# Edge-message phase (`wide`): third gather buffer, six-block loop unrolling, and index loads split from the other block loads

A Trainium2 kernel in raw Bass, reviewed for correctness before it was run.

## The reference

~~~python
import numpy as np
import jax
import jax.numpy as jnp
def _softmax(x, axis=-1):
    return jax.nn.softmax(x, axis=axis)
def _gelu(x):
    return jax.nn.gelu(x, approximate=True)
def _silu(x):
    return jax.nn.silu(x)
def _sigmoid(x):
    return jax.nn.sigmoid(x)
def _layernorm(x, axis=-1, eps=1e-05):
    m = jnp.mean(x, axis=axis, keepdims=True)
    v = jnp.var(x, axis=axis, keepdims=True)
    return (x - m) / jnp.sqrt(v + eps)
def _scatter_add(tgt, idx, src, axis=0):
    return tgt.at[idx].add(src)
def _segment_sum(src, seg, n):
    return jax.ops.segment_sum(src, seg, n)
kernel_name = 'mk_gnn_resnorm_d4_gnn_r8_47b7a5'
def setup_inputs(seed: int=0):
    np.random.seed(seed)
    _w = jnp.asarray
    def _rec_inputs():
        import jax
        import jax.numpy as jnp
        _gk = jax.random.key(seed)
        x = -0.0005121 + 1.001 * jax.random.normal(jax.random.fold_in(_gk, 1), (12500, 64), jnp.float32)
        _s = jax.random.randint(jax.random.fold_in(_gk, 2), (200000,), 0, 12500, jnp.int32)
        _d = jax.random.randint(jax.random.fold_in(_gk, 3), (200000,), 0, 12500, jnp.int32)
        _loop = jnp.arange(12500, dtype=jnp.int32)
        src = jnp.concatenate([_s, _d, _loop])
        dst = jnp.concatenate([_d, _s, _loop])
        _o = jnp.argsort(dst, stable=True)
        src = src[_o]
        dst = dst[_o]
        edge_attr_32 = 0.000216709 + 1.00012 * jax.random.normal(jax.random.fold_in(_gk, 12), (412500, 32), jnp.float32)
        edge_type_64 = jax.random.randint(jax.random.fold_in(_gk, 14), (412500,), 0, 64, jnp.int32)
        edge_weight1 = jax.random.uniform(jax.random.fold_in(_gk, 15), (412500, 1), jnp.float32, 0.0, 0.999998)
        return (x, src, dst, edge_attr_32, edge_type_64, edge_weight1)
    x, src, dst, edge_attr_32, edge_type_64, edge_weight1 = _rec_inputs()
    def _L0_gnn_setup():
        import jax, jax.numpy as jnp
        import numpy as np
        N_NODES = 6250
        N_EDGES = 200000
        IN_F = 64
        OUT_F = 64
        NUM_RELS = 64
        NUM_BASES = 64
        BN_EPS = 1e-05
        key = jax.random.key(seed)
        ks = jax.random.split(key, 12)
        node_feats = jax.random.normal(ks[0], (N_NODES, IN_F), dtype=jnp.float32)
        src = jax.random.randint(ks[1], (N_EDGES,), 0, N_NODES, dtype=jnp.int32)
        dst = jax.random.randint(ks[2], (N_EDGES,), 0, N_NODES, dtype=jnp.int32)
        etype = jax.random.randint(ks[3], (N_EDGES,), 0, NUM_RELS, dtype=jnp.int32)
        norm = jax.random.uniform(ks[4], (N_EDGES, 1), dtype=jnp.float32)
        basis = jax.random.normal(ks[5], (NUM_BASES, IN_F, OUT_F), dtype=jnp.float32) * (1.0 / np.sqrt(IN_F))
        comp = jax.random.normal(ks[6], (NUM_RELS, NUM_BASES), dtype=jnp.float32) * (1.0 / np.sqrt(NUM_BASES))
        bias = jnp.zeros((OUT_F,), dtype=jnp.float32)
        res_w = jax.random.normal(ks[7], (OUT_F, IN_F), dtype=jnp.float32) * (1.0 / np.sqrt(IN_F))
        res_b = jnp.zeros((OUT_F,), dtype=jnp.float32)
        gamma = jnp.ones((OUT_F,), dtype=jnp.float32)
        beta = jnp.zeros((OUT_F,), dtype=jnp.float32)
        return {'node_feats': node_feats, 'src': src, 'dst': dst, 'etype': etype, 'norm': norm, 'basis': basis, 'comp': comp, 'bias': bias, 'res_w': res_w, 'res_b': res_b, 'gamma': gamma, 'beta': beta}
    _L0_gnn_all = _L0_gnn_setup()
    _L0_gnn_in = {k: v for k, v in _L0_gnn_all.items() if k in ('basis', 'comp', 'bias', 'res_w', 'res_b', 'gamma', 'beta')}
    del _L0_gnn_all
    def _L1_gnn_setup():
        import jax, jax.numpy as jnp
        import numpy as np
        from jax.ops import segment_sum
        N_NODES = 12500
        N_EDGES = 200000
        IN_CH, HIDDEN, OUT_CH = (64, 128, 64)
        def _gcn_prep(edge_index, n_nodes):
            loops = jnp.arange(n_nodes, dtype=edge_index.dtype)
            src = jnp.concatenate([edge_index[0], loops])
            dst = jnp.concatenate([edge_index[1], loops])
            deg = segment_sum(jnp.ones_like(dst, dtype=jnp.float32), dst, num_segments=n_nodes)
            dinv = jax.lax.rsqrt(jnp.maximum(deg, 1.0))
            norm = dinv[src] * dinv[dst]
            return (src, dst, norm)
        def _gcn_conv(h, W, b, src, dst, norm, n_nodes):
            m = h @ W
            agg = segment_sum(m[src] * norm[:, None], dst, num_segments=n_nodes)
            return agg + b
        key = jax.random.key(seed)
        ks = jax.random.split(key, 6)
        x = jax.random.normal(ks[0], (N_NODES, IN_CH), dtype=jnp.float32)
        edge_index = jax.random.randint(ks[1], (2, N_EDGES), 0, N_NODES, dtype=jnp.int32)
        W1 = jax.random.normal(ks[2], (IN_CH, HIDDEN), dtype=jnp.float32) * (1.0 / np.sqrt(IN_CH))
        b1 = jnp.zeros((HIDDEN,), dtype=jnp.float32)
        W2 = jax.random.normal(ks[3], (HIDDEN, OUT_CH), dtype=jnp.float32) * (1.0 / np.sqrt(HIDDEN))
        b2 = jnp.zeros((OUT_CH,), dtype=jnp.float32)
        return {'x': x, 'edge_index': edge_index, 'W1': W1, 'b1': b1, 'W2': W2, 'b2': b2}
    _L1_gnn_all = _L1_gnn_setup()
    _L1_gnn_in = {k: v for k, v in _L1_gnn_all.items() if k in ('W1', 'b1', 'W2', 'b2')}
    del _L1_gnn_all
    def _L2_gnn_setup():
        import jax, jax.numpy as jnp
        import numpy as np
        N_NODES = 6250
        N_EDGES = 100000
        D_NODE = 64
        D_EDGE = 32
        D_HID = 128
        def _mlp(x, W1, b1, W2, b2):
            return jax.nn.relu(x @ W1 + b1) @ W2 + b2
        key = jax.random.key(seed)
        ks = jax.random.split(key, 12)
        inp = {'nodes': jax.random.normal(ks[0], (N_NODES, D_NODE), dtype=jnp.float32), 'row': jax.random.randint(ks[1], (N_EDGES,), 0, N_NODES, dtype=jnp.int32), 'col': jax.random.randint(ks[2], (N_EDGES,), 0, N_NODES, dtype=jnp.int32), 'edge_features': jax.random.normal(ks[3], (N_EDGES, D_EDGE), dtype=jnp.float32)}
        d_in_msg = 2 * D_NODE + D_EDGE
        inp['mW1'] = jax.random.normal(ks[4], (d_in_msg, D_HID), dtype=jnp.float32) / np.sqrt(d_in_msg)
        inp['mb1'] = jnp.zeros((D_HID,), dtype=jnp.float32)
        inp['mW2'] = jax.random.normal(ks[5], (D_HID, D_NODE), dtype=jnp.float32) / np.sqrt(D_HID)
        inp['mb2'] = jnp.zeros((D_NODE,), dtype=jnp.float32)
        d_in_upd = 2 * D_NODE
        inp['uW1'] = jax.random.normal(ks[6], (d_in_upd, D_HID), dtype=jnp.float32) / np.sqrt(d_in_upd)
        inp['ub1'] = jnp.zeros((D_HID,), dtype=jnp.float32)
        inp['uW2'] = jax.random.normal(ks[7], (D_HID, D_NODE), dtype=jnp.float32) / np.sqrt(D_HID)
        inp['ub2'] = jnp.zeros((D_NODE,), dtype=jnp.float32)
        return inp
    _L2_gnn_all = _L2_gnn_setup()
    _L2_gnn_in = {k: v for k, v in _L2_gnn_all.items() if k in ('mW1', 'mb1', 'mW2', 'mb2', 'uW1', 'ub1', 'uW2', 'ub2')}
    del _L2_gnn_all
    def _L3_gnn_setup():
        import jax, jax.numpy as jnp
        import numpy as np
        N_NODES = 12500
        key = jax.random.key(seed)
        k1, k2 = jax.random.split(key)
        x = jax.random.normal(k1, (N_NODES, 64), dtype=jnp.float32)
        edge_index = jax.random.randint(k2, (2, 156250), 0, N_NODES, dtype=jnp.int64)
        return {'x': x, 'edge_index': edge_index}
    _L3_gnn_all = _L3_gnn_setup()
    _L3_gnn_in = {k: v for k, v in _L3_gnn_all.items() if k in ()}
    del _L3_gnn_all
    return {'x': x, 'src': src, 'dst': dst, 'edge_attr_32': edge_attr_32, 'edge_type_64': edge_type_64, 'edge_weight1': edge_weight1, 'L0_gnn_basis': _L0_gnn_in['basis'], 'L0_gnn_comp': _L0_gnn_in['comp'], 'L0_gnn_bias': _L0_gnn_in['bias'], 'L0_gnn_res_w': _L0_gnn_in['res_w'], 'L0_gnn_res_b': _L0_gnn_in['res_b'], 'L0_gnn_gamma': _L0_gnn_in['gamma'], 'L0_gnn_beta': _L0_gnn_in['beta'], 'L1_gnn_W1': _L1_gnn_in['W1'], 'L1_gnn_b1': _L1_gnn_in['b1'], 'L1_gnn_W2': _L1_gnn_in['W2'], 'L1_gnn_b2': _L1_gnn_in['b2'], 'L2_gnn_mW1': _L2_gnn_in['mW1'], 'L2_gnn_mb1': _L2_gnn_in['mb1'], 'L2_gnn_mW2': _L2_gnn_in['mW2'], 'L2_gnn_mb2': _L2_gnn_in['mb2'], 'L2_gnn_uW1': _L2_gnn_in['uW1'], 'L2_gnn_ub1': _L2_gnn_in['ub1'], 'L2_gnn_uW2': _L2_gnn_in['uW2'], 'L2_gnn_ub2': _L2_gnn_in['ub2']}
def reference(x, src, dst, edge_attr_32, edge_type_64, edge_weight1, L0_gnn_basis, L0_gnn_comp, L0_gnn_bias, L0_gnn_res_w, L0_gnn_res_b, L0_gnn_gamma, L0_gnn_beta, L1_gnn_W1, L1_gnn_b1, L1_gnn_W2, L1_gnn_b2, L2_gnn_mW1, L2_gnn_mb1, L2_gnn_mW2, L2_gnn_mb2, L2_gnn_uW1, L2_gnn_ub1, L2_gnn_uW2, L2_gnn_ub2):
    import jax
    import jax.numpy as jnp
    def _L0_gnn_ref(node_feats, src, dst, etype, norm, basis, comp, bias, res_w, res_b, gamma, beta):
        import jax, jax.numpy as jnp
        import numpy as np
        N_NODES = 6250
        N_EDGES = 200000
        IN_F = 64
        OUT_F = 64
        NUM_RELS = 64
        NUM_BASES = 64
        BN_EPS = 1e-05
        N = node_feats.shape[0]
        R = comp.shape[0]
        W = jnp.einsum('rb,bio->rio', comp, basis)
        msg = node_feats[src] * norm
        seg = etype.astype(jnp.int32) * N + dst
        s = jax.ops.segment_sum(msg, seg, num_segments=R * N)
        s = s.reshape(R, N, -1)
        h = jnp.einsum('rni,rio->no', s, W) + bias
        h = jax.nn.relu(h)
        res = jax.nn.relu(node_feats @ res_w.T + res_b)
        y = h + res
        mean = jnp.mean(y, axis=0)
        var = jnp.var(y, axis=0)
        return (y - mean) * jax.lax.rsqrt(var + BN_EPS) * gamma + beta
    def _L1_gnn_ref(x, edge_index, W1, b1, W2, b2):
        import jax, jax.numpy as jnp
        import numpy as np
        from jax.ops import segment_sum
        N_NODES = 12500
        N_EDGES = 200000
        IN_CH, HIDDEN, OUT_CH = (64, 128, 64)
        def _gcn_prep(edge_index, n_nodes):
            loops = jnp.arange(n_nodes, dtype=edge_index.dtype)
            src = jnp.concatenate([edge_index[0], loops])
            dst = jnp.concatenate([edge_index[1], loops])
            deg = segment_sum(jnp.ones_like(dst, dtype=jnp.float32), dst, num_segments=n_nodes)
            dinv = jax.lax.rsqrt(jnp.maximum(deg, 1.0))
            norm = dinv[src] * dinv[dst]
            return (src, dst, norm)
        def _gcn_conv(h, W, b, src, dst, norm, n_nodes):
            m = h @ W
            agg = segment_sum(m[src] * norm[:, None], dst, num_segments=n_nodes)
            return agg + b
        n = x.shape[0]
        src, dst, norm = _gcn_prep(edge_index, n)
        h1 = jax.nn.relu(_gcn_conv(x, W1, b1, src, dst, norm, n))
        h2 = _gcn_conv(h1, W2, b2, src, dst, norm, n)
        return h2
    def _L2_gnn_ref(nodes, row, col, edge_features, mW1, mb1, mW2, mb2, uW1, ub1, uW2, ub2):
        import jax, jax.numpy as jnp
        import numpy as np
        N_NODES = 6250
        N_EDGES = 100000
        D_NODE = 64
        D_EDGE = 32
        D_HID = 128
        def _mlp(x, W1, b1, W2, b2):
            return jax.nn.relu(x @ W1 + b1) @ W2 + b2
        msg_in = jnp.concatenate([nodes[row], nodes[col], edge_features], axis=-1)
        messages = _mlp(msg_in, mW1, mb1, mW2, mb2)
        aggregated = jax.ops.segment_sum(messages, col, num_segments=nodes.shape[0])
        upd_in = jnp.concatenate([nodes, aggregated], axis=-1)
        return _mlp(upd_in, uW1, ub1, uW2, ub2)
    def _L3_gnn_ref(x, edge_index):
        import jax, jax.numpy as jnp
        import numpy as np
        N_NODES = 12500
        col = edge_index[1]
        messages = x[col]
        out = jax.ops.segment_sum(messages, col, num_segments=x.shape[0])
        return out
    edge_index = jnp.stack([src, dst])
    x = _layernorm(x + _L0_gnn_ref(x, src, dst, edge_type_64, edge_weight1, L0_gnn_basis, L0_gnn_comp, L0_gnn_bias, L0_gnn_res_w, L0_gnn_res_b, L0_gnn_gamma, L0_gnn_beta), axis=-1)
    x = _layernorm(x + _L1_gnn_ref(x, edge_index, L1_gnn_W1, L1_gnn_b1, L1_gnn_W2, L1_gnn_b2), axis=-1)
    x = _layernorm(x + _L2_gnn_ref(x, src, dst, edge_attr_32, L2_gnn_mW1, L2_gnn_mb1, L2_gnn_mW2, L2_gnn_mb2, L2_gnn_uW1, L2_gnn_ub1, L2_gnn_uW2, L2_gnn_ub2), axis=-1)
    x = _layernorm(x + _L3_gnn_ref(x, edge_index), axis=-1)
    return x
_drawn_inputs = setup_inputs
def setup_inputs(seed=0):
    import zlib
    import numpy as np
    out = dict(_drawn_inputs(seed))
    spreads = {'L0_gnn_bias': (0.0, 0.8),
     'L0_gnn_res_b': (0.0, 0.733),
     'L0_gnn_gamma': (1.0, 0.2),
     'L0_gnn_beta': (0.0, 0.1),
     'L1_gnn_b1': (0.0, 0.1),
     'L1_gnn_b2': (0.0, 0.1),
     'L2_gnn_mb1': (0.0, 0.1),
     'L2_gnn_mb2': (0.0, 0.1),
     'L2_gnn_ub1': (0.0, 0.8),
     'L2_gnn_ub2': (0.0, 0.791)}
    factors = {}
    for name, (base, spread) in spreads.items():
        noise = np.random.default_rng([zlib.crc32(name.encode()), seed]).standard_normal(out[name].shape)
        drawn = base * np.exp(spread * noise) if base else spread * noise
        out[name] = jnp.asarray(drawn.astype(out[name].dtype))
    for name, factor in factors.items():
        out[name] = (out[name] * factor).astype(out[name].dtype)
    return out
~~~

## The kernel before

This version passed the check below.

Parts that the change does not touch are left out, as marked.

~~~python
import numpy as np
import concourse.bass as bass
from concourse import mybir
from contextlib import ExitStack
F32 = mybir.dt.float32
I32 = mybir.dt.int32
BF16 = mybir.dt.bfloat16
ALU = mybir.AluOpType
ACT = mybir.ActivationFunctionType
AX = mybir.AxisListType
N = 12500
E = 412500
P = 128
NT = 98
NP = NT * P
LAST = N - (NT - 1) * P
K = 24
KB = 26
EB = K * P
NB = 135
NR = 64
NQ = K // 4
ACCW = NP + P
NPAD = NB * EB - E
KL = -(-E // P) - (NB - 1) * K
FAR = 1 << 20
NCH = NB * K
MW = 4 * K + 1
KA = 25
NA = -(-E // (P * KA))
LA = -(-E // P) - (NA - 1) * KA
NPA = NA * KA * P - E
NCA = NA * KA
MA = 5 * KA + 1
W = 5
D = KA * W
HD = NT // 2 * D
GN = 4
GC = KA // GN
GM = KA - (GN - 1) * GC
TR = -(-KA // 3)
RS = GM * ((W + 1) * NT + P)
PC_N = 7
GRP = [(g * 4, min(4, NT - g * 4)) for g in range((NT + 3) // 4)]
EPS = 1e-5
def build(nc, x, xT, meta, metaA, dstp, d0, d0s, jrow, half, dstr, wgt, efT, base, basa, ident, iota, basis, compT, l0v, res_wT,
          W1, l1b1, W2, l1b2, mW1, mb1, mW2, mb2, uW1, ub1, uW2, ub2, out):
    ctx = ExitStack()
    with ctx:
        def sb(name, shape, dt=F32):
            return ctx.enter_context(nc.sbuf_tensor(name, shape, dt))
        def dram(name, shape, dt=F32):
            return nc.dram_tensor(name, shape, dt).ap()
        Yd = dram("Yd", (NP, NR * 64))
        Td = dram("Td", (NP, 64))
        Ud = dram("Ud", (NP, 64))
        Pd = dram("Pd", (NP, P))
        Qd = dram("Qd", (NP + P, P))
        Ad = dram("Ad", (NP + P, P))
# ... lines 60 to 66 left out
        X = sb("X", [P, NT * 64])
        Z = sb("Z", [P, NT * 65])
# ... lines 69 to 82 left out
        G = [big[:, j * KB * P:(j + 1) * KB * P] for j in range(2)]
        OH = [big[:, (j + 2) * KB * P:(j + 3) * KB * P] for j in range(2)]
        mt = [sb(f"mt{j}", [P, MA], I32) for j in range(2)]
        ix = [sb(f"ix{j}", [P, KA], I32) for j in range(2)]
        rel = [sb(f"rel{j}", [P, K]) for j in range(2)]
        PT_ = ctx.enter_context(nc.psum_tensor("ps", [P, 4096], F32))
        PS = [PT_[:, 512 * i:512 * (i + 1)] for i in range(8)]
# ... lines 90 to 97 left out
        stored = ctx.enter_context(nc.semaphore("stored"))
        DENSE = {}
        def phase(names, body):
            again = [n for n in names if n in DENSE]
            if again:
                with nc.Block() as block:
                    @block.sync
                    def _(e):
                        for n in again:
                            e.sem_clear(DENSE[n])
            DENSE.update({n: ctx.enter_context(nc.semaphore(n)) for n in names if n not in DENSE})
            with ExitStack() as s:
                body(DENSE, s.enter_context(nc.Block()), s)
        used = []
        GENERAL = ["sa", "sb", "st", "sv", "su", "sn", "sz", "sl", "sq", "sr", "sx", "sw", "sk"]
        def edge_phase(names, body, *swdge):
            own = {n: ctx.enter_context(nc.semaphore(f"p{len(used)}_{n}")) for n in ("sg", "sh", "sc") + swdge}
            used.append(own)
            phase(GENERAL + names, lambda sm, block, s: body(sm | own, block, s))
        def blocks(e, turn, count, between=None):
            turn(0, 0, 0)
            if between:
                between()
            with e.Fori(0, count // 2, 1) as i:
                turn(2 * i + 1, 1, i)
                turn(2 * i + 2, 0, i + 1)
        def short_blocks(e, turn, count):
            turn(0, 0, 0)
            with e.Fori(0, count // 2 - 1, 1) as i:
                turn(2 * i + 1, 1, i)
                turn(2 * i + 2, 0, i + 1)
            turn(count - 2, 1, count // 2 - 1)
            turn(count - 1, 0, count // 2)
        def at(b, n):
            return type(b) is int and b == n
        def reg(e, v):
            return v if type(v) is int else e.snap(v)
        def chain(eng, sem):
            n = [0]
            def link(ins):
                n[0] += 1
                ins.then_inc(sem, 1)
                eng.wait_ge(sem, n[0])
            return link
        def vec(i, n=64):
            return vb[:, i * 128:i * 128 + n]
        V_BIAS, V_RESB, V_GAM, V_BET, V_B1, V_B2, V_MB1, V_MB2, V_UB2 = range(9)
        def ytab(sm, block, s):
            def loc(name, shape, dt=F32):
                return s.enter_context(nc.sbuf_tensor(name, shape, dt))
# ... lines 148 to 152 left out
            R = [loc(f"R{q}", [P, 4096], BF16) for q in range(3)]
# ... lines 154 to 164 left out
            H = 2048
            LO, HI = slice(0, 64), slice(64, P)
# ... lines 167 to 175 left out
            def _(e):
# ... lines 177 to 191 left out
                e.wait_ge(sm["l"], 16 * len(loads))
                e.sem_inc(sm["go"], 1)
                e.dma_start(di, dstp).then_inc(sm["d"], 16)
                e.dma_start(d0i, d0.to_broadcast([P, NCA + 1])).then_inc(sm["d"], 16)
# ... lines 196 to 238 left out
            def _(e):
# ... lines 240 to 248 left out
                for t in range(NT):
                    e.wait_ge(sm["sp"], 7 * (t // 4 + 1))
                    q, a = (t // 4) % 2, slice((t % 4) * P, (t % 4 + 1) * P)
                    for c in range(8):
                        if t:
                            e.wait_ge(sm["cv" if c % 2 == 0 else "ca"], 4 * (t - 1) + c // 2 + 1)
                        o = slice(c * 512, (c + 1) * 512)
                        nc.tensor.matmul(PS[c][:, :], xA[q][:, a], R[0][:, o], start=True, stop=False)
# ... lines 257 to 323 left out
        def typed_pass(sm, block, s):
            table = Yd.rearrange("n (r o) -> (n r) o", o=64)
            def loc(name, shape, dt=F32):
                return s.enter_context(nc.sbuf_tensor(name, shape, dt))
            gv = [big[:, KA * 65 * j:KA * 65 * (j + 1)].rearrange("p (k f) -> p k f", f=65) for j in range(2)]
            o0, o1 = KA * 130, KA * 130 + KA * P
            oh = big[:, o0:o1].rearrange("p (k n) -> p k n", n=P)
# ... lines 331 to 339 left out
            TL = -(-LA // 3)
            chunks = [slice(GC * g, GC * (g + 1) if g < GN - 1 else KA) for g in range(GN)]
            def copied(b, t):
                return 3 * b + t // 3 + 1
# ... lines 344 to 346 left out
            trip = [PT_[:, 1024 + 1536 * q:2560 + 1536 * q].rearrange("p (s x) -> p s x", s=3)[:, :, 0:W * NT].rearrange(
                "p s (d c) -> p c s d", c=NT) for q in range(2)]
            wgt_ = [mt[j][:, MA - KA:MA].bitcast(F32) for j in range(2)]
            def two(v):
                return v.rearrange("p (s k) -> p s k", k=KA)
            def sync(e):
                def load(b, j):
                    e.dma_start(mt[j][:, :], metaA[b]).then_inc(sm[f"m{j}"], 16)
                def store(b, j, i):
                    if at(b, NA - 1):
                        e.wait_ge(sm[f"av{(TL - 1) % 3}"], copied(b, TL - 1))
                    else:
                        e.wait_ge(sm[f"av{(TR - 1) % 3}"], reg(e, copied(b, TR - 1)))
                    e.dma_start(Aj[j][i], aj[j]).then_inc(sm[f"o{j}"], 16)
                def turn(b, j, i):
                    if type(b) is not int or b + 2 < NA:
                        b = reg(e, b)
                        e.wait_ge(sm["pw"], reg(e, b + 1))
                        load(b + 2, j)
                    store(b, j, i)
                load(0, 0)
                load(1, 1)
                short_blocks(e, turn, NA)
                for j in range(2):
                    e.wait_ge(sm[f"m{j}"], 16 * (NA // 2 + 1 - j))
                    e.wait_ge(sm[f"o{j}"], 16 * (NA // 2 + 2 - j))
            def gpsimd(e):
                def turn(b, j, i):
                    if not at(b, 0):
                        e.wait_ge(sm["pe"], reg(e, b))
                    e.wait_ge(sm["ix"], reg(e, b + 1))
                    e.sem_inc(sm["pool"], 1)
                    for k in range(LA if at(b, NA - 1) else KA):
                        e.indirect_dma_start(
                            gv[j][:, k, 0:64], None, table,
                            bass.IndirectOffsetOnAxis(ap=ix[j][:, k:k + 1], axis=0)).then_inc(sm[f"g{j}"], 16)
                short_blocks(e, turn, NA)
            def vector(e):
                for h in range(4):
# ... lines 386 to 390 left out
                for j in range(2):
                    nc.vector.memset(gv[j][:, :, 64:65], 1.0).then_inc(sm["io"], 1)
                def prep(b, j, loaded, n):
                    e.wait_ge(sm[f"m{j}"], loaded)
                    nc.vector.scalar_tensor_tensor(out=ix[j][:, :], in0=mt[j][:, 0:KA], scalar=float(NR),
                                                   in1=mt[j][:, KA:2 * KA], op0=ALU.mult, op1=ALU.add).then_inc(sm["ix"], 1)
                    nc.vector.tensor_scalar(cl[j][:, 0:KA], mt[j][:, 0:KA], 7, None, ALU.logical_shift_right)
                    nc.vector.tensor_scalar(cl[j][:, KA:2 * KA], mt[j][:, 0:KA], P - 1, None, ALU.bitwise_and)
                    nc.vector.tensor_tensor(vw[j][:, 0:KA], mt[j][:, 2 * KA:3 * KA], mt[j][:, 3 * KA:4 * KA], ALU.subtract)
                    nc.vector.tensor_tensor(vw[j][:, KA:2 * KA], mt[j][:, 3 * KA + 1:4 * KA + 1], mt[j][:, 2 * KA:3 * KA],
                                            ALU.subtract)
                    nc.vector.tensor_tensor(rl[j][:, :], mt[j][:, 2 * KA:3 * KA], mt[j][:, 3 * KA:3 * KA + 1].to_broadcast([P, KA]),
                                            ALU.subtract).then_inc(sm["pr"], 1)
                    e.wait_ge(sm["pr"], n)
# ... lines 405 to 421 left out
                def turn(b, j, i):
                    first, last, b = at(b, 0), at(b, NA - 1), reg(e, b)
                    n, c0, c1, c2 = reg(e, b + 1), reg(e, 3 * b), reg(e, 3 * b + 1), reg(e, 3 * b + 2)
                    kn = LA if last else KA
                    if not first:
                        e.wait_ge(sm["cm0"], c0)
# ... lines 428 to 431 left out
                    if not last:
                        prep(b + 1, 1 - j, 16 * (i + 1 + j), reg(e, b + 2))
                    e.wait_ge(sm["cm0"], c1)
                    group(j, 1, n)
# ... lines 436 to 445 left out
                    e.wait_ge(sm[f"g{j}"], 16 * KA * i + 16 * kn)
                    nc.vector.tensor_tensor(gv[j][:, 0:kn, 0:64], gv[j][:, 0:kn, 0:64], bc_f(pw[j][:, 0:kn], kn, 64),
                                            ALU.mult).then_inc(sm["mul"], 1)
                e.wait_ge(sm["io"], 8)
                prep(0, 0, 16, 1)
                weight(0)
                short_blocks(e, turn, NA)
                e.wait_ge(sm["pe"], NA + 1)
                add(NA - 1, 0)
            def tensor(e):
                e.sem_inc(sm["pe"], 1)
                def turn(b, j, i):
                    first, last, b = at(b, 0), at(b, NA - 1), reg(e, b)
                    n, done = reg(e, b + 1), [reg(e, 3 * b + h) for h in range(4)]
                    for k in range(LA if last else KA):
                        g, t = min(k // GC, GN - 1), k // 3
                        c = k - GC * g
# ... lines 463 to 469 left out
                        nc.tensor.matmul(PS[q][:, 0:W * NT], olo[r][:, c, :], one[r][:, c, :], start=True, stop=False)
                        pr, pc = (r, c - 1) if c else (1 - r, GC - 1 if g else GM - 1)
                        mm = nc.tensor.matmul(PS[q][:, 0:NT], olo[pr][:, pc, :], oex[pr][:, pc, :], start=False, stop=True)
                        if k % 3 == 2 or k == (LA if last else KA) - 1:
                            mm.then_inc(sm[f"cm{t % 3}"], 1)
                    e.wait_ge(sm["mul"], n)
                    kn = LA if last else KA
                    for k in range(kn):
                        mm = nc.tensor.matmul(ag[j], gv[j][:, k, :], oh[:, k, :], start=(k == 0), stop=(k == kn - 1))
                    mm.then_inc(sm["pe"], 1)
                short_blocks(e, turn, NA)
            def scalar(e):
                e.sem_inc(sm["o0"], 16)
                e.sem_inc(sm["o1"], 16)
                def turn(b, j, i):
                    done = [reg(e, 3 * b + h) for h in (1, 2, 3)]
                    e.wait_ge(sm[f"o{j}"], 16 * i + 16)
                    for t in range(TL if at(b, NA - 1) else TR):
                        e.wait_ge(sm[f"cm{t % 3}"], done[t // 3])
                        m = min(3, KA - 3 * t)
                        nc.scalar.activation(aw[j][:, :, 3 * t:3 * t + m, :], trip[(j + t) % 2][:, :, 0:m, :],
                                             ACT.Copy).then_inc(sm[f"av{t % 3}"], 1)
                short_blocks(e, turn, NA)
            choose(sm, block, {"sync": sync, "gpsimd": gpsimd, "vector": vector, "tensor": tensor, "scalar": scalar},
                   general(sm, table, True, False))
        def conv(table, tag, stores):
            def body(sm, block, s):
                wz = big[:, 0:NT * 96].bitcast(BF16).rearrange("p (t f) -> p t f", f=192)
                HB = HD + P - D
                b0 = NT * 96 + HB // 2
                buf = [big[:, NT * 96:b0].bitcast(BF16),
                       s.enter_context(nc.sbuf_tensor(f"cb{tag}0", [P, HB], BF16))[:, :],
                       s.enter_context(nc.sbuf_tensor(f"cb{tag}1", [P, HB], BF16))[:, :],
                       Z[:, 0:HB // 2].bitcast(BF16)]
                rest = [s.enter_context(nc.sbuf_tensor(f"cr{tag}{j}", [P, PT * 64], F32))[:, :].rearrange("p (t f) -> p t f", f=64)
                        for j in range(2)]
                tt = [s.enter_context(nc.sbuf_tensor(f"ct{tag}{j}", [P, 64], F32)) for j in range(2)]
                tp = [s.enter_context(nc.sbuf_tensor(f"cp{tag}{j}", [P, 192], BF16)) for j in range(2)]
                sel = [s.enter_context(nc.sbuf_tensor(f"cs{tag}{j}", [P, D], BF16)) for j in range(2)]
# ... lines 509 to 617 left out
        def general(sm, table, typed, wide, stores=0):
            F = P if wide else 65 if typed else 64
            FG = P if wide else 64
            L = 11 if wide else 9
# ... lines 622 to 655 left out
            def gpsimd(e):
# ... lines 657 to 661 left out
                def f(b, k, c):
                    e.wait_ge(sm["sb"], c + 1)
                    e.sem_inc(sm["sq"], 1)
                    e.indirect_dma_start(msg[:, 0:FG], None, table,
                                         bass.IndirectOffsetOnAxis(ap=iS, axis=0)).then_inc(sm["sg"], 16)
                    e.indirect_dma_start(cur, None, Ad, bass.IndirectOffsetOnAxis(ap=iD, axis=0)).then_inc(sm["sh"], 16)
                    if wide:
                        e.indirect_dma_start(Qg, None, Qd, bass.IndirectOffsetOnAxis(ap=iD, axis=0)).then_inc(sm["si"], 16)
                    e.wait_ge(sm["sn"], c + 1)
                    e.sem_inc(sm["sq"], 1)
                    e.indirect_dma_start(Ad, bass.IndirectOffsetOnAxis(ap=iO, axis=0), new, None).then_inc(sm["sc"], 16)
                    e.wait_ge(sm["sc"], c * 16 + 16)
                    e.sem_inc(sm["sk"], 1)
# ... lines 675 to 745 left out
        PT = 14
        NPC = NT // PT
        PC = [slice(p * PT, (p + 1) * PT) for p in range(NPC)]
        def ln_vector(e, link, sm, src, d, sq, pre=None):
            def step(p):
                if p < NPC:
                    if pre:
# ... lines 753 to 760 left out
                if p == NPC:
                    nc.vector.tensor_scalar(st2[:, :], st2[:, :], 1.0 / 64, EPS, ALU.mult, ALU.add).then_inc(sm["v"], 1)
            return step
        def ln_scalar(e, sm, d, sq, p):
            e.wait_ge(sm["ld"], p + 1)
# ... lines 766 to 769 left out
        def dense0(sm, block, s):
# ... lines 771 to 778 left out
            NG = len(GRP)
# ... lines 780 to 814 left out
            def _(e):
# ... lines 816 to 836 left out
                nc.vector.scalar_tensor_tensor(out=sft, in0=mean, scalar=scl, in1=bet, op0=ALU.mult,
                                               op1=ALU.add).then_inc(sm["ss"], 1)
                step = ln_vector(e, link, sm, z3, d3, sq3)
                for g, (t0, n) in enumerate(GRP):
                    e.wait_ge(sm["at2"], g + 1)
# ... lines 842 to 845 left out
                    for p in range(NPC):
                        if g == at(p):
                            e.wait_ge(sm["zx"], g + 1)
                            step(p)
                step(NPC)
                nc.vector.tensor_scalar(dg1, deg[:, :], 1.0, 1.0, ALU.add, ALU.max).then_inc(sm["dg"], 1)
                e.wait_ge(sm["dg"], 2)
# ... lines 853 to 913 left out
        def dense1(sm, block, s):
            hT = [OH[1][:, 512 * q:512 * q + 512] for q in range(2)]
            d2 = OH[0][:, 0:NT]
            NG = len(GRP)
# ... lines 918 to 922 left out
            def _(e):
# ... lines 924 to 927 left out
                for g, (t0, n) in enumerate(GRP):
                    if g % 2 and g < NG - 1:
                        continue
                    a = 0 if g == 0 else GRP[g - 1 if g % 2 == 0 else g][0]
                    e.wait_ge(sm["z"], g + 1)
                    e.dma_start(Ud[a * P:(t0 + n) * P, :].rearrange("(t p) f -> p t f", p=P),
# ... lines 934 to 987 left out
        def dense1b(sm, block, s):
# ... lines 989 to 991 left out
            NG = len(GRP)
            @block.sync
            def _(e):
# ... lines 995 to 998 left out
                for g, (t0, n) in enumerate(GRP):
                    e.wait_ge(sm["ep"], g + 1)
                    e.dma_start(Pd[t0 * P:(t0 + n) * P, :].rearrange("(t p) f -> p t f", p=P),
                                pq[g % 3][:, 0:n, 0:128]).then_inc(sm[f"o{g % 3}"], 16)
                    e.wait_ge(sm["eq"], g + 1)
# ... lines 1004 to 1042 left out
            def _(e):
# ... lines 1044 to 1053 left out
                def pre(p):
                    link(nc.vector.tensor_tensor(z3[:, PC[p], :], z3[:, PC[p], :], x3[:, PC[p], :], ALU.add))
                step = ln_vector(e, link, sm, z3, z3, sq3, pre)
                for p in range(NPC + 1):
                    step(p)
                e.wait_ge(sm["r"], 1)
                link(nc.vector.reciprocal(st2[:, :], st2[:, :]))
# ... lines 1061 to 1085 left out
                    nc.scalar.activation(xT2[g % 2][0:64, 0:n * P], PS[g % 2][0:64, 0:n * P], ACT.Copy).then_inc(sm["xc"], 1)
                xcopy(0)
                for g, (t0, n) in enumerate(GRP):
                    if g + 1 < NG:
                        xcopy(g + 1)
                    e.wait_ge(sm["pp"], 2 * g + 1)
                    if g >= 3:
                        e.wait_ge(sm[f"o{g % 3}"], 32 * (g // 3))
                    b = PS[2 + g % 2][:, 0:n * P].rearrange("p (t f) -> p t f", f=P)
                    nc.scalar.activation(pq[g % 3][:, 0:n, 0:128], b, ACT.Copy).then_inc(sm["ep"], 1)
        def wide(sm, block, s):
            HR, ST = 96, 3
            C = K // ST
            HK, NH, SW = K // 2, K * P // 2, C * P
            oh = [OH[j][:, 0:K * P // 2].bitcast(BF16).rearrange("p (k n) -> p k n", n=P) for j in range(2)]
            gv = [G[j][:, 0:K * P].rearrange("p (k n) -> p k n", n=P) for j in range(2)]
            parts = [v.bitcast(BF16) for v in (OH[0][:, K * P // 2:K * P // 2 + 3 * SW // 2],
                                               OH[1][:, K * P // 2:K * P // 2 + 3 * SW // 2], Z[:, K * P:K * P + 3 * SW // 2])]
            part = [v.rearrange("p (c s f) -> p s c f", c=C, s=3) for v in parts]
            te = [Z[:, 0:K * P], s.enter_context(nc.sbuf_tensor("te", [P, K * P], F32))[:, :]]
            dr = s.enter_context(nc.sbuf_tensor("dr", [HR, K * P], I32))
            total = s.enter_context(nc.sbuf_tensor("total", [P, P], F32))
            qw = [[s.enter_context(nc.sbuf_tensor(f"qw{j}{h}", [P, P], F32)) for h in range(2)] for j in range(2)]
            step = [PT_[:, SW * q:SW * (q + 1)] for q in range(ST)]
            step3 = [v.rearrange("p (c f) -> p c f", f=P) for v in step]
            ag = PS[6][:, 0:3 * P]
            ioP, col, turned = PS[7][:, 0:P], PS[7][0:HR, P:P + 2], PS[6][:, 3 * P:4 * P]
            def sync(e):
                for j in range(2):
                    for h in range(2):
                        e.dma_start(qw[j][h][HR:P, :], mW1[128:160, :]).then_inc(sm["w"], 16)
                def load(b, j):
                    e.dma_start(mt[j][:, 0:MW], meta[b]).then_inc(sm[f"m{j}"], 16)
                    e.dma_start(dr[:, :], dstr[b].to_broadcast([HR, K * P])).then_inc(sm["dq"], 16)
                    e.dma_start(te[j][HR:P, :], efT[b].rearrange("f c n -> f (c n)")).then_inc(sm[f"f{j}"], 16)
                def turn(b, j, i):
                    if type(b) is not int or b + 2 < NB:
                        e.wait_ge(sm["x2"], reg(e, b + 2))
                        load(b + 2, j)
                load(0, 0)
                e.wait_ge(sm["ot"], 1)
                load(1, 1)
                short_blocks(e, turn, NB)
                for j in range(2):
                    e.wait_ge(sm[f"m{j}"], 16 * (NB // 2 + 1 - j))
                    e.wait_ge(sm[f"f{j}"], 48 * (NB // 2 + 1 - j))
                e.wait_ge(sm["dq"], 16 * NB)
            def gpsimd(e):
                def turn(b, j, i):
                    if not at(b, 0):
                        e.wait_ge(sm["x2"], reg(e, b))
                    e.wait_ge(sm[f"m{j}"], 16 * i + 16)
                    e.sem_inc(sm["pool"], 1)
                    for k in range(KL if at(b, NB - 1) else K):
                        e.indirect_dma_start(gv[j][:, k, :], None, Pd,
                                             bass.IndirectOffsetOnAxis(ap=mt[j][:, k:k + 1], axis=0)
                                             ).then_inc(sm[f"g{j}"], 16)
                short_blocks(e, turn, NB)
            def vector(e):
                e.sem_inc(sm["x2"], 1)
                nc.vector.tensor_copy(ioP, io[:, :]).then_inc(sm["io"], 1)
                def prep(j, loaded, n, row):
                    e.wait_ge(sm[f"m{j}"], loaded)
                    nc.vector.tensor_scalar(col, mt[j][0:HR, 3 * K:4 * K].rearrange("p (h k) -> p h k", h=2)[:, :, 0],
                                            pcol[0:HR, :], None, ALU.add)
                    nc.vector.tensor_tensor(rel[j][:, 0:K], mt[j][:, 2 * K:3 * K],
                                            mt[j][:, 3 * K:3 * K + 1].to_broadcast([P, K]), ALU.subtract).then_inc(sm["rel"], 1)
                    e.wait_ge(sm["rel"], n)
                    e.wait_ge(sm["dq"], row)
                    nc.vector.tensor_tensor(te[j][0:HR, :].rearrange("p (h n) -> p h n", h=2),
                                            dr[:, :].rearrange("p (h n) -> p h n", h=2),
                                            col.unsqueeze(2).to_broadcast([HR, 2, NH]), ALU.is_equal).then_inc(sm["ot"], 1)
                def targets(j):
                    nc.vector.tensor_tensor(oh[j], bc_t(ioP, K, P), bc_f(rel[j][:, 0:K], K, P),
                                            ALU.is_equal).then_inc(sm["oh"], 1)
                def gather(q, j, n):
                    e.wait_ge(sm[f"p{q}"], n)
                    nc.vector.tensor_tensor(step[q], step[q], G[j][:, SW * q:SW * (q + 1)], ALU.add).then_inc(sm[f"x{q}"], 1)
                def middle(q, n):
                    e.wait_ge(sm[f"hi{q}"], n)
                    nc.vector.scalar_tensor_tensor(out=step3[q], in0=step3[q], scalar=0.0, in1=part[q][:, 0], op0=ALU.max,
                                                   op1=ALU.subtract).then_inc(sm[f"y{q}"], 1)
                def low(q, n):
                    e.wait_ge(sm[f"c{q}"], n)
                    nc.vector.tensor_tensor(part[q][:, 2], step3[q], part[q][:, 1], ALU.subtract).then_inc(sm[f"o{q}"], 1)
                def add_parts(b):
                    e.wait_ge(sm["ag"], b)
                    nc.vector.tensor_reduce(total[:, :], ag.rearrange("p (s f) -> p f s", s=3), AX.X,
                                            ALU.add).then_inc(sm["sm"], 1)
                def add(b, n):
                    at = e.value_load(basei[0:1, bass.ds(b, 1)], min_val=0, max_val=N)
                    e.wait_ge(sm["tr"], n)
                    dst = acc[:, bass.ds(at, P)]
                    nc.vector.tensor_tensor(dst, dst, turned, ALU.add).then_inc(sm["acc"], 1)
                def turn(b, j, i):
                    first, last, b = at(b, 0), at(b, NB - 1), reg(e, b)
                    n = reg(e, b + 1)
                    if not last:
                        prep(1 - j, 16 * (i + 1 + j), reg(e, b + 2), 16 * b + 32)
                    e.wait_ge(sm[f"g{j}"], 16 * K * i + 16 * (KL if last else K))
                    gather(0, j, n)
                    if last:
                        middle(0, n)
                        add_parts(b)
                        add(b - 1, b)
                        low(0, n)
                        return
                    gather(1, j, n)
                    middle(0, n)
                    gather(2, j, n)
                    if not first:
                        add_parts(b)
                    middle(1, n)
                    if not first:
                        add(b - 1, b)
                    low(0, n)
                    middle(2, n)
                    low(1, n)
                    low(2, n)
                    targets(1 - j)
                e.wait_ge(sm["io"], 1)
                prep(0, 16, 1, 16)
                targets(0)
                short_blocks(e, turn, NB)
                add_parts(NB)
                add(NB - 1, NB)
            def scalar(e):
                def load(b, j):
                    for h in range(2):
                        at = e.value_load(halfi[0:1, bass.ds(2 * b + h, 1)], min_val=0, max_val=N)
                        e.dma_start(qw[j][h][0:HR, :], Qd[bass.ds(at, HR), :]).then_inc(sm[f"f{j}"], 16)
                def high(q, n):
                    e.wait_ge(sm[f"x{q}"], n)
                    nc.scalar.activation(part[q][:, 0], step3[q], ACT.Relu).then_inc(sm[f"hi{q}"], 1)
                def middle(q, n):
                    e.wait_ge(sm[f"y{q}"], n)
                    nc.scalar.activation(part[q][:, 1], step3[q], ACT.Copy).then_inc(sm[f"c{q}"], 1)
                def turn(b, j, i):
                    n = reg(e, b + 1)
                    high(0, n)
                    if at(b, NB - 1):
                        middle(0, n)
                        return
                    high(1, n)
                    middle(0, n)
                    high(2, reg(e, b + 2))
                    middle(1, n)
                    middle(2, n)
                    if type(b) is not int or b + 2 < NB:
                        load(b + 2, j)
                load(0, 0)
                load(1, 1)
                short_blocks(e, turn, NB)
            def tensor(e):
                def pre(j, q):
                    for c in range(C):
                        k = C * q + c
                        last = nc.tensor.matmul(step[q][:, c * P:(c + 1) * P], te[j][:, k * P:(k + 1) * P],
                                                qw[j][k // HK][:, :], start=True, stop=True)
                    last.then_inc(sm[f"p{q}"], 1)
                def agg(j, q, chunks=K):
# ... lines 1247 to 1256 left out
                def turn(b, j, i):
                    first, last, b = at(b, 0), at(b, NB - 1), reg(e, b)
                    nxt = 1 if at(b, NB - 2) else 0 if last else ST
                    n = reg(e, b + 1)
                    if not first:
                        turned_sum(b)
                    for q in range(1 if last else ST):
                        e.wait_ge(sm[f"o{q}"], n)
                        agg(j, q, KL if last else K)
                        if q == 0 and nxt:
                            e.wait_ge(sm[f"f{1 - j}"], 48 * (i + j) + 48)
# ... lines 1268 to 1272 left out
                for q in range(ST):
                    pre(0, q)
                short_blocks(e, turn, NB)
                turned_sum(NB)
            choose(sm, block, {"sync": sync, "gpsimd": gpsimd, "vector": vector, "tensor": tensor, "scalar": scalar},
                   general(sm, Pd, False, True))
        def dense2(sm, block, s):
            cat = [OH[0][:, 512 * q:512 * q + 512].rearrange("p (t f) -> p t f", f=P) for q in range(2)]
# ... lines 1281 to 1287 left out
            NG = len(GRP)
# ... lines 1289 to 1349 left out
            def _(e):
# ... lines 1351 to 1363 left out
                link(nc.vector.tensor_scalar(dg1, deg[:, :], 1.0, None, ALU.add))
                step = ln_vector(e, link, sm, z3, z3, sq3)
                for g in range(NG + 3):
                    if g < NG:
# ... lines 1368 to 1370 left out
                    for p in range(NPC):
                        if g == at(p):
                            e.wait_ge(sm["c4"], g - 2)
                            step(p)
                step(NPC)
                e.wait_ge(sm["v"], 1)
                link(nc.vector.tensor_scalar(st1[:, :], st2[:, :], EPS, None, ALU.subtract))
                e.sem_inc(sm["sv"], 1)
                e.wait_ge(sm["r"], 1)
                link(nc.vector.reciprocal(st2[:, :], st2[:, :]))
# ... lines 1381 to 1412 left out
                        if g == at(p) + 2:
                            ln_scalar(e, sm, z3, sq3, p)
                e.wait_ge(sm["sv"], 1)
                roots(e, sm, 1, st2[:, :])
                roots(e, sm, 2, st2[:, :])
        edge_phase(["m0", "m1", "o0", "o1", "ix", "pool", "mul", "pe", "io", "pw", "pr", "vw", "acc"] + [
            f"{n}{t}" for n, c in (("cm", 3), ("av", 3), ("gb", 4)) for t in range(c)], typed_pass, "g0", "g1")
        phase(["w", "x0", "x1", "x2", "one", "cv", "pe", "rl", "y", "bd", "bq", "ss", "sc", "at2", "zx", "d", "v", "r", "ld", "lq",
               "dg", "tv", "o", "at", "ac"], dense0)
        edge_phase(["w0", "w1", "w2", "w3", "fr", "s1", "s2", "s3", "s5", "zf", "ce", "ct", "tr"], conv(Td, 0, 16 * NPC))
        phase(["w", "zw", "o", "p", "q", "t", "h", "z", "c", "a"], dense1)
        edge_phase(["w0", "w1", "w2", "w3", "fr", "s1", "s2", "s3", "s5", "zf", "ce", "ct", "tr"], conv(Ud, 1, 16 * (NPC + 13)))
        phase(["w", "zq", "oz", "ep", "eq", "o0", "o1", "o2", "pe", "ev", "xt", "xc", "pp", "d", "v", "r", "ld", "lq",
               "xb", "tv"], dense1b)
        edge_phase(["m0", "m1", "f0", "f1", "dq", "w", "io", "ot", "oh", "rel", "pool", "ag", "tr", "sm", "acc"] + [
            f"{n}{q}" for n in ("p", "x", "hi", "y", "c", "o") for q in range(3)], wide, "g0", "g1", "si")
        phase(["w", "o", "p1", "p2", "p3", "p4", "c1", "c2", "c3", "c4", "cp", "d", "v", "r", "ld", "lq",
               "sv", "tv"], dense2)
def _blocks(a, fill, NB=NB, K=K):
    full = np.empty(((NB + 2) * K * P,), a.dtype)
    full[:E], full[E:] = a.reshape(-1), fill
    return full.reshape(NB + 2, K, P).transpose(0, 2, 1)
def kernel(**inputs):
    import concourse.bacc as _bacc
    from concourse.bass_utils import run_bass_kernel_spmd as _run
    g = {k: np.asarray(v) for k, v in inputs.items()}
    src, dst, typ = (_blocks(g[n], f) for n, f in (("src", np.arange(NPAD + 2 * EB) * 97 % N), ("dst", FAR),
                                                   ("edge_type_64", 0)))
    srcA, dstA, typA = (_blocks(g[n], f, NA, KA) for n, f in (("src", np.arange(NPA + 2 * KA * P) * 97 % N), ("dst", FAR),
                                                              ("edge_type_64", 0)))
    xp = np.zeros((NP, 64), np.float32)
# ... lines 1444 to 1455 left out
    arrays = {
        "x": xp.reshape(NT, P, 64).transpose(1, 0, 2).reshape(P, NT * 64),
        "xT": xp.T,
        "meta": np.concatenate([src, typ, dst, np.broadcast_to(d0b[:, None, :], (NB + 2, P, K + 1))], axis=2),
        "metaA": np.concatenate([srcA, typA, dstA, np.broadcast_to(d0a[:, None, :], (NA + 2, P, KA + 1)),
                                 _blocks(g["edge_weight1"], 0, NA, KA).view(np.int32)], axis=2),
# ... lines 1462 to 1465 left out
        "jrow": np.tile(np.arange(W, dtype=np.float32), KA)[:, None],
# ... lines 1467 to 1472 left out
        "iota": np.tile(np.arange(P, dtype=np.float32), (P, 1)),
# ... lines 1474 to 1492 left out
    for name, a in arrays.items():
        a = np.ascontiguousarray(a)
        feed[f"in_{name}"] = a
        args[name] = nc.dram_tensor(f"in_{name}", a.shape, mybir.dt.from_np(a.dtype), kind="ExternalInput").ap()
    args["out"] = nc.dram_tensor("out_0", (P, NT, 64), F32, kind="ExternalOutput").ap()
# ... lines 1498 to 1502 left out
~~~

## The change

The change lets the indirect gathers of `Pd` rows run one block further ahead of the vector engine. Gathered rows rotate through three SBUF buffers with semaphores `g0`, `g1`, `g2`, while metadata, one-hot and edge-feature buffers still alternate between two. A new helper, `six_blocks`, unrolls six turns per trip so that both rotations have fixed buffer numbers. The sync engine issues each block's index load as soon as the old indices are consumed, ahead of the `dr` and `te` loads.

~~~diff
--- before.py
+++ after.py
@@ -127,8 +127,15 @@
                 turn(2 * i + 1, 1, i)
                 turn(2 * i + 2, 0, i + 1)
             turn(count - 2, 1, count // 2 - 1)
             turn(count - 1, 0, count // 2)
+        def six_blocks(e, turn, count):
+            turn(0, 0, 0, 0, 0)
+            with e.Fori(0, (count - 3) // 6, 1) as i:
+                for u in range(1, 7):
+                    turn(6 * i + u, u % 2, 3 * i + u // 2, u % 3, 2 * i + u // 3)
+            for b in (count - 2, count - 1):
+                turn(b, b % 2, b // 2, b % 3, b // 3)
         def at(b, n):
             return type(b) is int and b == n
         def reg(e, v):
             return v if type(v) is int else e.snap(v)
@@ -1097,9 +1104,10 @@
             HR, ST = 96, 3
             C = K // ST
             HK, NH, SW = K // 2, K * P // 2, C * P
             oh = [OH[j][:, 0:K * P // 2].bitcast(BF16).rearrange("p (k n) -> p k n", n=P) for j in range(2)]
-            gv = [G[j][:, 0:K * P].rearrange("p (k n) -> p k n", n=P) for j in range(2)]
+            rows = [G[0][:, 0:K * P], G[1][:, 0:K * P], s.enter_context(nc.sbuf_tensor("rows2", [P, K * P], F32))[:, :]]
+            gv = [v.rearrange("p (k n) -> p k n", n=P) for v in rows]
             parts = [v.bitcast(BF16) for v in (OH[0][:, K * P // 2:K * P // 2 + 3 * SW // 2],
                                                OH[1][:, K * P // 2:K * P // 2 + 3 * SW // 2], Z[:, K * P:K * P + 3 * SW // 2])]
             part = [v.rearrange("p (c s f) -> p s c f", c=C, s=3) for v in parts]
             te = [Z[:, 0:K * P], s.enter_context(nc.sbuf_tensor("te", [P, K * P], F32))[:, :]]
@@ -1113,37 +1121,43 @@
             def sync(e):
                 for j in range(2):
                     for h in range(2):
                         e.dma_start(qw[j][h][HR:P, :], mW1[128:160, :]).then_inc(sm["w"], 16)
+                def indices(b, j):
+                    e.dma_start(mt[j][:, 0:MW], meta[b]).then_inc(sm[f"m{j}"], 16)
                 def load(b, j):
-                    e.dma_start(mt[j][:, 0:MW], meta[b]).then_inc(sm[f"m{j}"], 16)
                     e.dma_start(dr[:, :], dstr[b].to_broadcast([HR, K * P])).then_inc(sm["dq"], 16)
                     e.dma_start(te[j][HR:P, :], efT[b].rearrange("f c n -> f (c n)")).then_inc(sm[f"f{j}"], 16)
-                def turn(b, j, i):
+                def turn(b, j, i, m, h):
                     if type(b) is not int or b + 2 < NB:
-                        e.wait_ge(sm["x2"], reg(e, b + 2))
+                        e.wait_ge(sm[f"g{m}"], 16 * K * h + 16 * K)
+                        e.wait_ge(sm["rel"], reg(e, b + 1))
+                        indices(b + 2, j)
+                        e.wait_ge(sm["x2"], reg(e, b + 3))
                         load(b + 2, j)
+                indices(0, 0)
                 load(0, 0)
+                indices(1, 1)
                 e.wait_ge(sm["ot"], 1)
                 load(1, 1)
-                short_blocks(e, turn, NB)
+                six_blocks(e, turn, NB)
                 for j in range(2):
                     e.wait_ge(sm[f"m{j}"], 16 * (NB // 2 + 1 - j))
                     e.wait_ge(sm[f"f{j}"], 48 * (NB // 2 + 1 - j))
                 e.wait_ge(sm["dq"], 16 * NB)
             def gpsimd(e):
-                def turn(b, j, i):
+                def turn(b, j, i, m, h):
                     if not at(b, 0):
                         e.wait_ge(sm["x2"], reg(e, b))
                     e.wait_ge(sm[f"m{j}"], 16 * i + 16)
                     e.sem_inc(sm["pool"], 1)
                     for k in range(KL if at(b, NB - 1) else K):
-                        e.indirect_dma_start(gv[j][:, k, :], None, Pd,
+                        e.indirect_dma_start(gv[m][:, k, :], None, Pd,
                                              bass.IndirectOffsetOnAxis(ap=mt[j][:, k:k + 1], axis=0)
-                                             ).then_inc(sm[f"g{j}"], 16)
-                short_blocks(e, turn, NB)
+                                             ).then_inc(sm[f"g{m}"], 16)
+                six_blocks(e, turn, NB)
             def vector(e):
-                e.sem_inc(sm["x2"], 1)
+                e.sem_inc(sm["x2"], 2)
                 nc.vector.tensor_copy(ioP, io[:, :]).then_inc(sm["io"], 1)
                 def prep(j, loaded, n, row):
                     e.wait_ge(sm[f"m{j}"], loaded)
                     nc.vector.tensor_scalar(col, mt[j][0:HR, 3 * K:4 * K].rearrange("p (h k) -> p h k", h=2)[:, :, 0],
@@ -1157,11 +1171,11 @@
                                             col.unsqueeze(2).to_broadcast([HR, 2, NH]), ALU.is_equal).then_inc(sm["ot"], 1)
                 def targets(j):
                     nc.vector.tensor_tensor(oh[j], bc_t(ioP, K, P), bc_f(rel[j][:, 0:K], K, P),
                                             ALU.is_equal).then_inc(sm["oh"], 1)
-                def gather(q, j, n):
+                def gather(q, m, n):
                     e.wait_ge(sm[f"p{q}"], n)
-                    nc.vector.tensor_tensor(step[q], step[q], G[j][:, SW * q:SW * (q + 1)], ALU.add).then_inc(sm[f"x{q}"], 1)
+                    nc.vector.tensor_tensor(step[q], step[q], rows[m][:, SW * q:SW * (q + 1)], ALU.add).then_inc(sm[f"x{q}"], 1)
                 def middle(q, n):
                     e.wait_ge(sm[f"hi{q}"], n)
                     nc.vector.scalar_tensor_tensor(out=step3[q], in0=step3[q], scalar=0.0, in1=part[q][:, 0], op0=ALU.max,
                                                    op1=ALU.subtract).then_inc(sm[f"y{q}"], 1)
@@ -1176,24 +1190,24 @@
                     at = e.value_load(basei[0:1, bass.ds(b, 1)], min_val=0, max_val=N)
                     e.wait_ge(sm["tr"], n)
                     dst = acc[:, bass.ds(at, P)]
                     nc.vector.tensor_tensor(dst, dst, turned, ALU.add).then_inc(sm["acc"], 1)
-                def turn(b, j, i):
+                def turn(b, j, i, m, h):
                     first, last, b = at(b, 0), at(b, NB - 1), reg(e, b)
                     n = reg(e, b + 1)
                     if not last:
                         prep(1 - j, 16 * (i + 1 + j), reg(e, b + 2), 16 * b + 32)
-                    e.wait_ge(sm[f"g{j}"], 16 * K * i + 16 * (KL if last else K))
-                    gather(0, j, n)
+                    e.wait_ge(sm[f"g{m}"], 16 * K * h + 16 * (KL if last else K))
+                    gather(0, m, n)
                     if last:
                         middle(0, n)
                         add_parts(b)
                         add(b - 1, b)
                         low(0, n)
                         return
-                    gather(1, j, n)
+                    gather(1, m, n)
                     middle(0, n)
-                    gather(2, j, n)
+                    gather(2, m, n)
                     if not first:
                         add_parts(b)
                     middle(1, n)
                     if not first:
@@ -1205,9 +1219,9 @@
                     targets(1 - j)
                 e.wait_ge(sm["io"], 1)
                 prep(0, 16, 1, 16)
                 targets(0)
-                short_blocks(e, turn, NB)
+                six_blocks(e, turn, NB)
                 add_parts(NB)
                 add(NB - 1, NB)
             def scalar(e):
                 def load(b, j):
@@ -1227,9 +1241,9 @@
                         middle(0, n)
                         return
                     high(1, n)
                     middle(0, n)
-                    high(2, reg(e, b + 2))
+                    high(2, reg(e, b + 3))
                     middle(1, n)
                     middle(2, n)
                     if type(b) is not int or b + 2 < NB:
                         load(b + 2, j)
@@ -1424,9 +1438,9 @@
         edge_phase(["w0", "w1", "w2", "w3", "fr", "s1", "s2", "s3", "s5", "zf", "ce", "ct", "tr"], conv(Ud, 1, 16 * (NPC + 13)))
         phase(["w", "zq", "oz", "ep", "eq", "o0", "o1", "o2", "pe", "ev", "xt", "xc", "pp", "d", "v", "r", "ld", "lq",
                "xb", "tv"], dense1b)
         edge_phase(["m0", "m1", "f0", "f1", "dq", "w", "io", "ot", "oh", "rel", "pool", "ag", "tr", "sm", "acc"] + [
-            f"{n}{q}" for n in ("p", "x", "hi", "y", "c", "o") for q in range(3)], wide, "g0", "g1", "si")
+            f"{n}{q}" for n in ("p", "x", "hi", "y", "c", "o") for q in range(3)], wide, "g0", "g1", "g2", "si")
         phase(["w", "o", "p1", "p2", "p3", "p4", "c1", "c2", "c3", "c4", "cp", "d", "v", "r", "ld", "lq",
                "sv", "tv"], dense2)
 def _blocks(a, fill, NB=NB, K=K):
     full = np.empty(((NB + 2) * K * P,), a.dtype)
~~~

## The check

The check is the build for the chip, then a run in the instruction-level simulator with its race detector on. The run must end, and the outputs must be finite and agree with the reference within bounds. The ways it can end:

A. it passes
B. a data race: two accesses to the same memory (SBUF, PSUM or DRAM) that nothing orders, a PSUM bank conflict among them
C. a semaphore race: a wait that different increments can meet, or an increment or clear that is not ordered with a wait and can change what the wait sees
D. deadlock or hang: instructions wait on each other for ever, whether the build finds the cycle, the simulator stops, or the run times out
E. NaN or inf turns up in an output or on the way
F. wrong values: finite, but they differ from the reference by more than the check allows
G. a read of memory that was never written or still holds another tile's data, or an access out of bounds
H. the build refuses the kernel: no space, an operand or instruction that the hardware rules do not allow, or a check of the builder such as low-precision accumulation
I. the chip stops the program with an error

## The review, before the run

**Loop arithmetic.** `NB` is 135, so `(count - 3) // 6` gives 22 trips covering blocks 1 to 132. Block 0 and blocks 133 and 134 stand outside. For `b = 6*i + u`, the arguments `u % 2`, `3 * i + u // 2`, `u % 3` and `2 * i + u // 3` equal b%2, b//2, b%3 and b//3, also at u = 6. Tensor and scalar keep `short_blocks`, which visits the same blocks. Loops are per engine, so different trip counts are harmless.

**`x2` offset.** The vector engine now starts with `e.sem_inc(sm["x2"], 2)`, so `gather(2)` of block b brings it to b+3.
- Scalar waits for that value with `high(2, reg(e, b + 3))`.
- Sync waits b+3 before `load(b + 2, j)`, so `p2` of block b has fired and `te[j]` is free. `prep` of b+1 has read `dr`, because it precedes that gather.
- Gpsimd waits b, which means block b-3 has been consumed. That block is the previous user of `rows[b % 3]`.
- No shown tensor line waits on `x2`. The hidden tensor lines are unchanged and have no evident need of it.

**`g0`..`g2`.** Each full block adds 24·16 = 384. Vector and sync wait 384h + 384. For block 134, m = 2 and h = 44. Blocks 2 to 131 supply 44 full turns, and the wait adds 16·KL = 112, with KL = 7. Sync never waits on that partial block.
The next increments of `g{m}` come from block b+3. They need `indices(b+3)`, which sync issues in turn b+1, after its wait for block b. They also need `x2 >= b+3`, which follows vector's wait. No later increment can meet an earlier wait.

**Early overwrite of `mt[j]`.** This is the boldest part. Its readers are block b's gathers, covered by the `g{m}` wait, and the two reads in `prep`, covered by `rel >= b+1`. `prep(0)` makes `rel` 1 and prep of block b makes it b+1. The `col` instruction carries no increment but precedes the `rel` instruction on the same engine. The old code already used that same `rel` wait to order the `col` write. `targets` reads `rel[j]`, not `mt[j]`.
The `m{j}` waits of gpsimd and vector are both passed before `indices(b+2)` can increment again. Final counts of 68 and 67 loads match `16 * (NB // 2 + 1 - j)`.

**Deadlock.** Sync turn b needs block b's gathers. Those need `indices(b)` from turn b-2 and vector's turn b-3. Vector turn b needs `load(b+1)`, issued in sync turn b-1 after gather 2 of block b-1. Each of these chains leads back to an earlier block. At the start, `indices(0)`, `load(0)` and `indices(1)` precede the wait on `ot`, so `prep(0)` can run.

**Uninitialised reads.** Block 134 gathers 7 chunks, while `gather(0, m, n)` reads 8. Chunk 7 of `rows2` holds finite rows from block 131, and aggregation is limited to `KL`.

**PSUM and numerics.** The step banks, bank 6 and bank 7 keep their waits in unchanged order. Operations and accumulation order are the same.

**Build.** `g2` is added to the phase's own semaphores. The multiplied wait expressions are affine like the existing ones. Six turns need more register values, but these are short-lived.

**Least trusted place.** The `rows2` allocation adds 12,288 bytes per partition. Phase locals become about 39.4 KB, against roughly 33 KB visible in `conv`. `X`, `Z`, an fp32 `acc` of width `ACCW` and `big` at four `KB*P` slices come to about 154.5 KB, and small tables perhaps 10 KB. The total is near 204 KB, under the roughly 208 KiB (about 213 KB) that the Trainium skill's SBUF page calls usable. Some allocations are hidden, so this is an estimate.

A 82%, B 4%, C 2%, D 2%, E 1%, F 1%, G 1%, H 6%, I 1%

Forecast: A

## The result

The version failed with a data race.

~~~text
RaceCondition: Single-core race (core 0)
WRITE(ps) without proper synchronization with prior op READ(ps) which is DVE instruction #6026, but this WRITE is only synchronized with DVE instructions through #6025.
Prior Instruction I-13955 : DVE TensorTensor wait:S[dq]>=16 out=[dt.float32@Z_set:[[6370, 96], [1, 3072]]] in=[dt.int32@dr_set:[[3072, 96], [1, 3072]], dt.float32@ps_set+3712:[[4096, 96], [1, 2], [0, 1536]]] op=AluOpType.is_equal  update:S[ot]++1
Current Instruction I-13958 : DVE TensorScalarPtr wait:S[m1]>=16 out=[dt.float32@ps_set+3712:[[4096, 96], [1, 2]]] in=[dt.int32@mt1_set+72:[[126, 96], [12, 2]], dt.float32@pcol_set:[[1, 96], [1, 1]]] op0=AluOpType.add reverse0=False op1=AluOpType.bypass reverse1=False apply_transpose=False is_tensor_scalar_addr=False is_scalar_tensor_tensor=False is_tensor_tensor_scan=False negate_second_output=False 
~~~

## The repair

A later version passed the same check. Against the failing version:

~~~diff
--- before.py
+++ after.py
@@ -1154,18 +1154,20 @@
                         e.indirect_dma_start(gv[m][:, k, :], None, Pd,
                                              bass.IndirectOffsetOnAxis(ap=mt[j][:, k:k + 1], axis=0)
                                              ).then_inc(sm[f"g{m}"], 16)
                 six_blocks(e, turn, NB)
             def vector(e):
                 e.sem_inc(sm["x2"], 2)
                 nc.vector.tensor_copy(ioP, io[:, :]).then_inc(sm["io"], 1)
                 def prep(j, loaded, n, row):
                     e.wait_ge(sm[f"m{j}"], loaded)
+                    if type(n) is not int or n > 1:
+                        e.wait_ge(sm["ot"], n - 1)
                     nc.vector.tensor_scalar(col, mt[j][0:HR, 3 * K:4 * K].rearrange("p (h k) -> p h k", h=2)[:, :, 0],
                                             pcol[0:HR, :], None, ALU.add)
                     nc.vector.tensor_tensor(rel[j][:, 0:K], mt[j][:, 2 * K:3 * K],
                                             mt[j][:, 3 * K:3 * K + 1].to_broadcast([P, K]), ALU.subtract).then_inc(sm["rel"], 1)
                     e.wait_ge(sm["rel"], n)
                     e.wait_ge(sm["dq"], row)
                     nc.vector.tensor_tensor(te[j][0:HR, :].rearrange("p (h n) -> p h n", h=2),
                                             dr[:, :].rearrange("p (h n) -> p h n", h=2),
                                             col.unsqueeze(2).to_broadcast([HR, 2, NH]), ALU.is_equal).then_inc(sm["ot"], 1)
~~~

## Why

The fault lies in two lines of `sync`: `indices(1, 1)` now stands before `e.wait_ge(sm["ot"], 1)`. It took away an ordering that `prep` used without naming it.

**The shared bytes.** `col` is `PS[7][0:HR, P:P + 2]`, two fp32 columns starting at 7·512 + 128 = 3712. That is the `ps_set+3712` in both instructions of the message. There is one `col` for all blocks. Each `prep` writes it with `tensor_scalar` and later reads it in the `is_equal` that increments `ot`.

**Which trips.** The prior read waits on `dq` at 16. The row count is 16 only in `prep(0, 16, 1, 16)`, since inside `turn` it is `16 * b + 32`. The current write reads `mt1_set+72` (72 = 3K) and waits on `m1` at 16. `16 * (i + 1 + j)` with j = 0 gives 16 only for i = 0, so it is `prep(1, 16, 2, 32)` in turn 0. The pair is therefore block 0's read of `col` and block 1's write of it.

**Before the change.** `load(1, 1)` carried the `mt[1]` transfer and was issued after `e.wait_ge(sm["ot"], 1)`. A vector engine that saw `m1 >= 16` thereby knew that `ot` had reached 1, so block 0's `is_equal` had finished.

**After the change.** `indices(1, 1)` needs no `ot`, so `m1 >= 16` says nothing about that `is_equal`. Between the two instructions the vector code has only `targets(0)`, and no wait that covers the read. The last covering wait is `e.wait_ge(sm["rel"], n)`, whose increment comes from the `rel` subtraction just before the `is_equal`. That fits "only synchronized with DVE instructions through #6025" with the read at #6026.

**Later trips.** By the code, these stay ordered. In turn b, `prep` for block b+1 precedes `gather(0, m, n)`. That gather raises `x0`, scalar's `high(0, n)` waits for it and raises `hi0`, and vector's `middle(0, n)` waits for that. So block b+1's `is_equal` is done before turn b+1 writes `col` again. Between `prep(0)` and turn 0's `prep` there is no such round trip. No run tests this separately.

**The repair.** `e.wait_ge(sm["ot"], n - 1)` before the `col` write removes the fault. For block 1, n = 2 and the wait is `ot >= 1`, which is block 0's `is_equal`. For block b+1, n = b + 2 and the wait is for block b's. The guard `if type(n) is not int or n > 1` skips only `prep(0)`, which has no predecessor. The wait is a real ordering on the instruction that last read `col`, so it cures the fault. It cannot hang, because the awaited increment belongs to an earlier vector instruction whose own waits are already passed. By the `hi0` argument it is redundant in later turns.

The third gather buffer, `six_blocks`, the `x2` offset and `g2` are untouched by the repair, and the repaired version passed, so they have nothing to do with this failure. Moving `indices(1, 1)` back behind the `ot` wait should also order the pair (not run).

## On a chip

Nothing shown proves harm: both instructions run on the vector engine's in-order queue, with `targets(0)`, 3072 elements per partition, between them. The Trainium skill's VectorE page says queue order alone does not make a same-engine read after a write safe, but that one intervening DVE op removed the stale read. It gives no measurement for a write after a read, so harm here looks unlikely but is not settled.

## The review in hindsight

The step that went wrong is "The step banks, bank 6 and bank 7 keep their waits in unchanged order." The wait text in `prep` is indeed unchanged, but the review did not ask what `m1 >= 16` still implied once the load behind it was issued earlier.

The review came close twice. Under the early overwrite it listed the readers of `mt[j]`, the `col` instruction among them, and left out the reuse of the `col` bytes by the next `prep`, which depended on the same semaphore. Its remark that the `rel` wait orders the `col` write is true, but covers only the write before the read in one `prep`, not the next `prep`'s write after that read. Under deadlock it wrote "`indices(0)`, `load(0)` and `indices(1)` precede the wait on `ot`" and took this only as proof of progress.

Reading the vector code in order would have shown it: `prep(0, 16, 1, 16)`, `targets(0)`, then turn 0's `prep` writes the single `col` again. The only wait between the `is_equal` and that write is `m1`, and the diff moves `indices(1, 1)` in front of the `ot` wait that gave `m1` its meaning.

## What to carry to other kernels

When a load is issued earlier, its completion semaphore may prove less than before. For each wait on it, list every buffer the waiting engine touches next, not only the loaded one, and check what still orders each reuse. A single-buffered scratch such as `col` needs a wait or an explicit drain that covers its last read before the next write, even on one engine, and the prologue needs checking apart from the steady loop because its round trips through other engines may be missing.
